# A change to a kernel

A Trainium2 kernel in raw Bass. Each change is traced through the code before it is run; then its result is given, and at the end why.

## The inputs

From the reference program:

~~~python
kernel_name = 'mk_seq_preln_d1_jaxref_r4_6cd3c4'
_drawn_inputs = setup_inputs
def setup_inputs(seed: int=0):
    np.random.seed(seed)
    _w = jnp.asarray
    def _L0_attn_setup():
        import jax, jax.numpy as jnp
        import numpy as np
        D_MODEL = 512
        N_QUERY = 4
        N_HEAD = 8
        D_HEAD = D_MODEL // (N_QUERY * N_HEAD)
        D_KV = D_HEAD * N_HEAD
        BATCH, SEQ = (2, 512)
        key = jax.random.key(seed)
        ks = jax.random.split(key, 5)
        w_scale = 1.0 / np.sqrt(D_MODEL).astype(np.float32)
        x = jax.random.normal(ks[0], (BATCH, SEQ, D_MODEL), jnp.float32)
        Wq = jax.random.normal(ks[1], (D_MODEL, D_MODEL), jnp.float32) * w_scale
        Wk = jax.random.normal(ks[2], (D_KV, D_MODEL), jnp.float32) * w_scale
        Wv = jax.random.normal(ks[3], (D_KV, D_MODEL), jnp.float32) * w_scale
        memory = jax.random.normal(ks[4], (D_KV, D_KV), jnp.float32) * 0.02
        memory_norm = jnp.ones((D_KV, 1), jnp.float32)
        memory_weight = jnp.ones((1,), jnp.float32)
        return dict(x=x, Wq=Wq, Wk=Wk, Wv=Wv, memory=memory, memory_norm=memory_norm, memory_weight=memory_weight)
    _L0_attn_in = _L0_attn_setup()
    def _L0_ffn_setup():
        import jax, jax.numpy as jnp
        import numpy as np
        _FP8_DTYPE = jnp.float8_e4m3fn
        _FP8_MAX = 448.0
        key = jax.random.key(seed)
        k_x, k_w = jax.random.split(key)
        B, S, IN, OUT = (2, 2048, 512, 512)
        x = jax.random.normal(k_x, (B, S, IN), dtype=jnp.float32)
        w_f32 = jax.random.normal(k_w, (OUT, IN), dtype=jnp.float32) * 0.02
        weight = w_f32.astype(_FP8_DTYPE)
        weight_scale = jnp.asarray(1.5, dtype=jnp.float32)
        input_scale = jnp.asarray(0.75, dtype=jnp.bfloat16)
        return {'x': x, 'weight': weight, 'weight_scale': weight_scale, 'input_scale': input_scale}
    _L0_ffn_in = _L0_ffn_setup()
    _d = {'L0_attn_x': _L0_attn_in['x'], 'L0_attn_Wq': _L0_attn_in['Wq'], 'L0_attn_Wk': _L0_attn_in['Wk'], 'L0_attn_Wv': _L0_attn_in['Wv'], 'L0_attn_memory': _L0_attn_in['memory'], 'L0_attn_memory_norm': _L0_attn_in['memory_norm'], 'L0_attn_memory_weight': _L0_attn_in['memory_weight'], 'L0_ffn_weight': _L0_ffn_in['weight'], 'L0_ffn_weight_scale': _L0_ffn_in['weight_scale'], 'L0_ffn_input_scale': _L0_ffn_in['input_scale']}
    _x0 = _d['L0_attn_x']
    _d['L0_attn_x'] = jax.random.normal(jax.random.fold_in(jax.random.key(seed), 1), (2, 2048, 512), dtype=_x0.dtype)
    del _x0
    return _d
def setup_inputs(seed=0):
    import zlib
    import numpy as np
    out = dict(_drawn_inputs(seed))
    spreads = {'L0_attn_memory_norm': (1.0, 0.2)}
    factors = {'L0_attn_Wk': 2.805, 'L0_attn_Wv': 2.705}
    for name, (base, spread) in spreads.items():
        noise = np.random.default_rng([zlib.crc32(name.encode()), seed]).standard_normal(out[name].shape)
        drawn = base * np.exp(spread * noise) if base else spread * noise
        out[name] = jnp.asarray(drawn.astype(out[name].dtype))
    for name, factor in factors.items():
        out[name] = (out[name] * factor).astype(out[name].dtype)
    return out
~~~

## The kernel

This version passes the check below. Parts that the changes do not touch are left out, as marked.

~~~python
import math
from contextlib import ExitStack
import concourse.bass as bass
import numpy as np
from concourse import mybir
from concourse.alu_op_type import AluOpType as ALU
F32 = mybir.dt.float32
BF16 = mybir.dt.bfloat16
F32R = mybir.dt.float32r
I32 = mybir.dt.int32
U8 = mybir.dt.uint8
ACT = mybir.ActivationFunctionType
AX = mybir.AxisListType
P = 128
BATCH, SEQ, DM = 2, 2048, 512
HEADS, QG, DH = 8, 4, 16
KV = HEADS * DH
CH = 512
CPB = SEQ // CH
NG = BATCH * CPB
TPC = CH // P
KT = DM // P
NT = NG * TPC
ST = SEQ // P
VW = 32
SPLIT = 3
NORM_COPIES = VW // HEADS
Q_PART = (0, 0, 0, 1, 1, 2)
# ... lines 29 to 35 stand in the diff
LN_EPS = 1e-5
FP8_MAX = 448.0
ONE_FREE, TWO_FREE, THREE_FREE = 1, 2, 3
EARLY_UNITS = 2
# ... lines 40 to 43 left out
LATE_TILE = ST - 1
RING = 3
LATE_AT = (5, 7)
UNIT_TILE = [0, 0, LATE_TILE] + [j for j in range(1, LATE_TILE) for _ in range(2)]
UNIT_HALF = [0, 1, 0] + [h for j in range(1, LATE_TILE) for h in range(2)]
UNITS = len(UNIT_TILE)
LAST_UNIT = {j: u for u, j in enumerate(UNIT_TILE)}
# ... lines 51 to 53 left out
LAST_HEAD = NG * HEADS - 1
# ... lines 55 to 58 left out
PREFETCH_FROM = CPB + 2
PASSES = ((0, 0), (1, 0), (0, 1))
V_STRIP = QG + 1
STRIPS = [(c, o) for c in range(NG) for o in range(QG + 1 + (c < NG - 2))] + [(NG - 2, V_STRIP), (NG - 1, V_STRIP)]
STRIP_NUMBER = {co: s for s, co in enumerate(STRIPS)}
# ... lines 64 to 66 left out
TURN_AFTER = (3, 2)
# ... lines 68 to 78 left out
DECODE_STEPS = 8
# ... lines 80 to 83 left out
WEIGHT_TURN_AT = (22, 24, 26, 28)
def attention_ffn(nc, x, Wq, Wk, Wv, memory, memory_norm, memory_weight, weight, weight_scale, input_scale, out,
# ... lines 86 to 91 stand in the diff
            return ctx.enter_context(nc.sbuf_tensor(name, shape, dt))
        def sem(name):
            return ctx.enter_context(nc.semaphore(name))
        ps = ctx.enter_context(nc.psum_tensor("ps", [P, 8, 512], F32))
# ... lines 96 to 108 left out
        q_st = sb("q_st", [P, 2, QG * CH], BF16)
        k_st = sb("k_st", [P, 2, SEQ], BF16)
        v_st = sb("v_st", [P, 2, ST, VW], F32)
        wqT = sb("wqT", [P, KT, DM], F32R)
        wkT = sb("wkT", [P, KT, KV], F32R)
        wvT = sb("wvT", [P, KT, KV], F32R)
        rden = sb("rden", [P, QG, TPC], F32)
        mem_aug = sb("mem_aug", [P, KV + 1], F32)
        parts = sb("parts", [P, QG + 1, SPLIT, CH], BF16)
        q_sq = sb("q_sq", [P, QG, CH], BF16)
        k_sq = sb("k_sq", [P, CH], BF16)
        v_tiles = sb("v_tiles", [P, 2, HEADS, TPC, VW], F32)
        tile_work = [parts[:, :, :, :].rearrange("p o i s -> p (o i s)")[:, i * 2 * CH:(i + 1) * 2 * CH].bitcast(F32) for i in range(3)]
# ... lines 122 to 141 left out
        guard_rows = sb("guard_rows", [P, SPLIT, CH], BF16)
# ... lines 143 to 172 left out
        gm_parts = gm_space[:, 2 * P:2 * P + SPLIT * P].rearrange("p (i s) -> p i s", i=SPLIT)
# ... lines 174 to 191 left out
        x_loaded = [sem(f"x_loaded{i}") for i in range(2)]
# ... lines 193 to 206 left out
        w_split = sem("w_split")
# ... lines 208 to 210 left out
        stats_ready = sem("stats_ready")
# ... lines 212 to 219 left out
        proj_ready = sem("proj_ready")
        part1_ready = sem("part1_ready")
# ... lines 222 to 224 left out
        parts_stored = [sem(f"parts_stored{i}") for i in range(QG + 1)]
# ... lines 226 to 232 left out
        v_taken = sem("v_taken")
# ... lines 234 to 249 left out
        early_scores = sem("early_scores")
        keys_summed = sem("keys_summed")
        widest_ready = sem("widest_ready")
        guard_stored = sem("guard_stored")
        gm_loaded = sem("gm_loaded")
# ... lines 255 to 259 left out
        gm_stored = sem("gm_stored")
        operands_loaded = [sem(f"operands_loaded{i}") for i in range(2)]
# ... lines 262 to 285 left out
        def _(sp):
            def load_x(c, par):
# ... lines 288 to 294 stand in the diff
                sp.sem_inc(v_stored[par], 16)
            sp.sem_inc(y_stored, 16)
            sp.sem_inc(gm_stored, 16)
            sp.sem_inc(xqT_loaded, SIXTEEN_FREE)
            sp.sem_inc(x_loaded[0], 16)
# ... lines 300 to 307 left out
            sp.dma_start(mem_aug[:, 0:KV], memory).then_inc(small_loaded, 16)
            sp.dma_start(mem_aug[:, KV:KV + 1], memory_norm).then_inc(small_loaded, 16)
# ... lines 310 to 313 left out
            sp.dma_start(k_st[ROWS:AUG, :, :].rearrange("r a (c s) -> r (a c) s", s=CH),
                         ones_row[0:SPLIT, :].unsqueeze(1).to_broadcast([SPLIT, 2 * SEQ // CH, CH])).then_inc(key_ones_loaded, 16)
            def store_parts(c, par):
# ... lines 317 to 325 stand in the diff
                    if o < QG:
# ... lines 327 to 344 stand in the diff
                        sp.wait_ge(sigma_stored[0], 32)
                        sp.wait_ge(proj_ready, STRIP_NUMBER[c, QG - 1] + 1)
# ... lines 347 to 352 left out
                sp.wait_ge(v_tile_ready, c + 1 + ONE_FREE)
                sp.dma_start(v_dst(c), v_tiles[:, par, :, :, :].rearrange("p h t w -> p h (t w)")).then_inc(v_stored[par], 16)
# ... lines 355 to 386 stand in the diff
                sp.dma_start(v_st[:, par, :, :].rearrange("p (c t) w -> p c (t w)", c=CPB), v_src((g // CPB) * CPB, h))\
# ... lines 388 to 408 stand in the diff
                sp.wait_ge(early_scores, EARLY_UNITS)
                for par in range(2):
                    sp.wait_ge(operands_loaded[par], 16 * HEAD_LOADS)
# ... lines 412 to 426 stand in the diff
                sp.wait_ge(v_stored[par], 16 * (NG // 2 + 1))
            def load_block(g, h):
                n = g * HEADS + h
                par = h % 2
# ... lines 431 to 437 stand in the diff
                load_block(0, h)
            def store_chunk(g):
                sp.wait_ge(y_ready, (g + 1) * TPC + ONE_FREE)
                sp.dma_start(out_tiles[:, bass.ds(g * TPC, TPC), :], y_out[:, :, :]).then_inc(y_stored, 16)
            def turn_tile(tile):
                sp.wait_ge(xq_ready, tile + 1)
                sp.wait_ge(y_ready, tile + ONE_FREE)
                sp.sem_inc(turn_begun, 1)
                for k in range(KT):
                    sp.dma_start(xqT[:, k, :], xq_now[:, k * P:k * P + P], transpose=True).then_inc(xqT_loaded, 16)
            for h in range(HEADS):
# ... lines 449 to 451 left out
            with sp.Fori(2, NG) as g:
                for h in range(HEADS):
# ... lines 454 to 464 left out
        def _(pool_e):
# ... lines 466 to 473 left out
            pool_e.affine_select(out=blocks, in_=blocks, compare_op=ALU.is_ge, fill=0.0, base=0,
                                 pattern=[[0, QG], [-DH, HEADS], [0, NORM_COPIES]], channel_multiplier=1).then_inc(zeros_set, 1)
            pool_e.wait_ge(zeros_set, 4)
            pool_e.affine_select(out=blocks, in_=blocks, compare_op=ALU.is_ge, fill=0.0, base=DH - 1,
                                 pattern=[[0, QG], [DH, HEADS], [0, NORM_COPIES]], channel_multiplier=-1).then_inc(consts_set, 1)
# ... lines 479 to 481 left out
            pool_e.memset(v_tiles[:, :, :, :, DH:VW], 0.0).then_inc(zeros_set, 1)
            pool_e.wait_ge(zeros_set, 5)
            pool_e.memset(v_tiles[:, :, :, :, DH:DH + 1], 1.0).then_inc(ones_set, 1)
# ... lines 485 to 504 left out
            def chunk(c, par, last, first_guard=False):
                for o in range(QG + 1):
                    i = c * (QG + 1) + o
                    if o == 3 and first_guard:
                        pool_e.wait_ge(sq_ready, i)
                        bound_roots(0)
                        pool_e.wait_ge(bound_root, 1)
                    if last and o == QG:
                        continue
                    pool_e.wait_ge(part1_ready, i + 1)
                    if o < QG:
                        if c >= 1:
                            pool_e.wait_ge(n2_ready, 2 * c - 1)
                        squares = q_sq[:, o, :]
                    else:
                        if c >= 1:
                            pool_e.wait_ge(n2_ready, 2 * c)
                        squares = k_sq[:, :]
                    pool_e.tensor_tensor(squares, parts[:, o, 0, :], parts[:, o, 0, :], ALU.mult).then_inc(sq_ready, 1)
                if c + 2 < NG:
                    rstd_of(c + 2, par)
                    normalise(c + 2, par)
# ... lines 527 to 530 left out
            for c in range(NG):
                chunk(c, c % 2, c == NG - 1, first_guard=c == CPB)
# ... lines 533 to 541 left out
        def _(act):
# ... lines 543 to 546 left out
            act.sem_inc(v_tile_ready, ONE_FREE)
            act.sem_inc(probs_ready, THREE_FREE)
# ... lines 549 to 551 left out
            def copy_weight(j):
                act.wait_ge(w_turned, j + 1)
                turned = ps[:, WEIGHT_BANK[j], :]
                if j < KT:
                    dst, src = wqT[:, :, j * P:j * P + P], turned.rearrange("p (k o) -> p k o", k=KT)
                else:
                    dst, src = (wkT, wvT)[j - KT][:, :, :].rearrange("p k o -> p (k o)"), turned
                act.activation(dst, src, ACT.Copy, scale=SCALE / EXP_UNIT if j == KT else 1.0).then_inc(w_copied, 1)
            for j in range(KT):
                copy_weight(j)
            def copy_x_high(c, par, ks):
                if c >= 2:
                    act.wait_ge(proj_ready, STRIP_NUMBER[c - 2, V_STRIP] + 1)
                for k in ks:
                    act.wait_ge(tp_ready, c * KT + k + 1)
# ... lines 567 to 573 stand in the diff
                act.activation(neg[:, o % 2, :], bank(c, o), ACT.Relu, scale=-1.0).then_inc(neg_ready, 1)
                if i >= 2:
# ... lines 576 to 578 left out
            def second_part(c, o):
                i = c * (QG + 1) + o
                act.wait_ge(rest_ready, i + 1)
                act.activation(parts[:, o, 1, :], bank(c, o), ACT.Copy).then_inc(part2_ready, 1)
            def square_keys(c):
                act.wait_ge(proj_ready, STRIP_NUMBER[c, QG] + 1)
                act.wait_ge(n2_ready, 2 * c)
                act.activation(k_sq[:, :], bank(c, QG), ACT.Square).then_inc(sq_ready, 1)
            def take_v(c):
                act.wait_ge(proj_ready, STRIP_NUMBER[c, V_STRIP] + 1)
                act.wait_ge(v_turned, c)
                act.activation(v_turn[:, :], bank(c, V_STRIP), ACT.Copy).then_inc(v_taken, 1)
            def copy_v(c, par):
# ... lines 592 to 594 left out
                act.activation(v_tiles[:, par, :, :, 0:DH], v_bank[c].rearrange("p (t h d) -> p h t d", t=TPC, h=HEADS),
                               ACT.Copy, scale=w_dot).then_inc(v_tile_ready, 1)
            def chunk(c, par):
                for o in range(QG + 1):
                    first_part(c, o)
                    if o < QG:
                        exp_neg(c, o)
                    if o > 0:
                        second_part(c, o - 1)
                    elif c == 0:
                        for j in (KT, KT + 1):
                            copy_weight(j)
                        act.wait_ge(small_loaded, 80)
                        act.activation(e_neg, mem_w, ACT.Exp, scale=-1.0).then_inc(e_neg_ready, 1)
                    else:
# ... lines 610 to 618 stand in the diff
                for o in range(QG + 1):
                    if o == QG:
                        square_keys(c)
# ... lines 622 to 630 stand in the diff
            copy_x_high(0, 0, range(KT))
            for c in range(NG - 1):
                chunk(c, c % 2)
            last_chunk(NG - 1, (NG - 1) % 2)
            for n in range(LAST_HEAD):
                for u in range(UNITS):
                    unit = n * UNITS + u
                    j, half_u = UNIT_TILE[u], UNIT_HALF[u]
                    held = late_probs if j == LATE_TILE else probs[:, j % RING, :]
                    act.wait_ge(scores_ready, unit + 1)
                    act.activation(held[:, half_u * 2 * CH:half_u * 2 * CH + 2 * CH],
# ... lines 642 to 656 left out
        def _(pe):
# ... lines 658 to 668 left out
            def turn_xn(c, ks):
                pe.wait_ge(xn_ready, c + 1)
                if c == 1:
                    pe.wait_ge(xn_rest_ready, 1)
                for k in ks:
                    if c > 0:
                        pe.wait_ge(x_low_ready, c * KT + max(k - 1, 0))
                    for t in range(TPC):
                        last = pe.transpose(turn_bank(c, k)[:, t * P:t * P + P], xn[:, t, k * P:k * P + P], ident[:, :])
                    last.then_inc(tp_ready, 1)
            def query_norms(c):
                pe.wait_ge(sq_ready, c * (QG + 1) + QG)
                pe.wait_ge(n2_used, 2 * c + 1)
                for o in range(QG):
                    rows = slice(VW * o, VW * o + VW)
# ... lines 684 to 690 left out
            def mean_key_norm(b):
                pe.wait_ge(k_mean_ready, b + 1)
                pe.matmul(k_norm[b], head_ones[:, :], k_mean_sq[:, b:b + 1], start=True, stop=True).then_inc(k_mean_norm, 1)
# ... lines 694 to 701 left out
            def bank_free(c, o):
# ... lines 703 to 708 left out
                if held_o == V_STRIP:
                    pe.wait_ge(v_taken, held_c + 1)
                else:
                    pe.wait_ge(part3_ready, held_c * (QG + 1) + held_o + 1)
            def project(c, par, o, ks=range(KT)):
                for k in ks:
                    for p in range(len(PASSES)):
                        last = product(c, par, o, k, p)
                if KT - 1 in ks:
                    last.then_inc(proj_ready, 1)
            def first_of_chunk(c, par):
# ... lines 720 to 726 left out
                last.then_inc(proj_ready, 1)
            def turn_v(c):
                pe.wait_ge(v_taken, c + 1)
# ... lines 730 to 734 left out
            def chunk(c, par, first_guard=False):
                for o in range(QG + 1):
                    bank_free(c, o)
                    if c == 0:
# ... lines 739 to 744 stand in the diff
                        if c == 0:
                            for j in (KT, KT + 1):
                                turn_weight(j)
                        else:
                            key_norms(c - 1)
                            turn_v(c - 1)
                    if first_guard and o == 2:
                        pe.wait_ge(v_tile_ready, c + 1)
                        mean_key_norm(0)
                    if c == 0 and o == TURN_AFTER[0]:
# ... lines 755 to 768 stand in the diff
                    if o == 0:
                        first_of_chunk(c, par)
                    else:
                        project(c, par, o)
# ... lines 773 to 775 left out
                project(c, par, QG, range(KT - 1))
                query_norms(c)
                project(c, par, QG, range(KT - 1, KT))
# ... lines 779 to 789 stand in the diff
                for b in range(BATCH):
                    last = pe.transpose(ranges_turned[:, b, :], bound[:, 6, b:b + 1], ident[:, :])
                last.then_inc(ranges_ready, 1)
                project(c, par, V_STRIP, range(KT - 1, KT))
            turn_xn(0, range(KT))
            for c in range(NG - 1):
                chunk(c, c % 2, first_guard=c == CPB)
            last_chunk(NG - 1, (NG - 1) % 2)
            def strip(dst, par, j, q):
                for c in range(P // VW):
                    keys = j * P + c * VW
                    last = pe.matmul(dst[VW * c:VW * c + VW, :], k_st[0:AUG, par, keys:keys + VW],
                                     q_st[0:AUG, par, q * CH:q * CH + CH], start=True, stop=True)
                return last
            def unit_scores(unit, par, j, half_u):
# ... lines 805 to 819 stand in the diff
                with pe.Fori(0, NG * HEADS) as n:
                    pe.wait_ge(gm_loaded, n * (16 * QK_LOADS) + 16 * QK_LOADS)
                    for u in range(QG * TPC):
                        pe.wait_ge(gm_scores_used, n * (QG * TPC) + u + ONE_FREE)
                        for c4 in range(CPB):
                            last = pe.matmul(ps[:, c4, :], q_st[0:ROWS, 0, u * P:u * P + P],
                                             k_st[0:ROWS, 0, c4 * CH:c4 * CH + CH], start=True, stop=True)
                        last.then_inc(gm_scores, 1)
# ... lines 828 to 834 stand in the diff
                pe.sem_inc(scores_ready, 1)
            pe.wait_ge(v_tile_ready, NG)
            pe.wait_ge(part3_ready, NG * (QG + 1))
            def scores(n, par, u):
                unit = n * UNITS + u
                if unit < EARLY_UNITS:
                    return
                pe.wait_ge(probs_ready, unit - SLOTS + 1 + THREE_FREE)
                unit_scores(unit, par, UNIT_TILE[u], UNIT_HALF[u]).then_inc(scores_ready, 1)
# ... lines 844 to 851 left out
            def weigh(n, par, j, held, places, first, last_tile):
                by_place = held.rearrange("p (i c s) -> p c i s", c=P // VW, s=VW)
                for c in range(P // VW):
                    last = pe.matmul(acc[par][VW * c:VW * c + VW, :].rearrange("v (i s) -> v i s", s=VW)[:, places, :],
                                     v_st[:, par, j, :], by_place[:, c, places, :], start=first, stop=last_tile)
                return last
            def weigh_v(n, par, j):
                weigh(n, par, j, probs[:, j % RING, :], slice(0, QG * TPC), j == 0, j == LATE_TILE - 1).then_inc(pv_done, 1)
            def weigh_late(n, par, half_t):
                middle = QG * TPC // 2
                if half_t == 0:
                    weigh(n, par, LATE_TILE, late_probs, slice(0, middle), False, False)
                else:
                    pe.wait_ge(late_ready, n + 1)
                    weigh(n, par, LATE_TILE, late_probs, slice(middle, 2 * middle), False, False).then_inc(pv_done, 1)
# ... lines 867 to 901 left out
            def head(n):
                par, trip = n % 2, n // 2
                ffn = trip - HEADS // 2
                pe.wait_ge(operands_loaded[par], (trip + 1) * 16 * HEAD_LOADS)
# ... lines 906 to 931 left out
            def last_scores(v):
# ... lines 933 to 936 left out
                for x in range(2):
                    for c in range(P // VW):
                        keys = (2 * pair + x) * P + c * VW
# ... lines 940 to 961 left out
            pe.wait_ge(operands_loaded[1], (LAST_HEAD // 2 + 1) * 16 * HEAD_LOADS)
# ... lines 963 to 995 left out
        def _(dve):
            dve.sem_inc(am_used, ONE_FREE)
            dve.sem_inc(acc_read, TWO_FREE)
            dve.sem_inc(n2_used, ONE_FREE)
            dve.sem_inc(gm_scores_used, ONE_FREE)
            dve.sem_inc(y_ready, ONE_FREE)
            def statistics(c):
                for t in range(TPC):
                    if c == 0:
                        dve.wait_ge(x_tile_loaded[t], 16)
                    last = dve.bn_stats(stats[:, t, :], resid[:, bass.ds(c * TPC + t, 1), :].rearrange("p a d -> p (a d)"))
                last.then_inc(stats_ready, 1)
            def mean_and_variance(par):
                for t in range(TPC):
                    last = dve.bn_aggr(moments[:, par, t, :], stats[:, t, :])
                last.then_inc(moments_ready, 1)
            def normalise(c, tiles, done):
# ... lines 1013 to 1017 left out
                last.then_inc(done, 1)
            def split_weight(j):
                dve.wait_ge(w_copied, j + 1)
                turned = ps[:, WEIGHT_BANK[j], :]
                if j < KT:
                    high, low = (w[:, :, j * P:j * P + P] for w in (wqT, wq_low))
                    dve.tensor_tensor(low, turned.rearrange("p (k o) -> p k o", k=KT), high.bitcast(F32), ALU.subtract)\
                        .then_inc(w_split, 1)
                else:
                    high, low = (w[:, :, :].rearrange("p k o -> p (k o)") for w in ((wkT, wk_low), (wvT, wv_low))[j - KT])
                    dve.scalar_tensor_tensor(low, turned, SCALE / EXP_UNIT if j == KT else 1.0, high.bitcast(F32),
                                             ALU.mult, ALU.subtract).then_inc(w_split, 1)
            def split_x(c, par, k):
                dve.wait_ge(x_high_ready, c * KT + k + 1)
                dve.tensor_tensor(x_low[:, par, k, :], turn_bank(c, k), x_high[:, par, k, :].bitcast(F32), ALU.subtract)\
                    .then_inc(x_low_ready, 1)
            statistics(0)
            dve.wait_ge(stats_ready, 1)
# ... lines 1036 to 1039 left out
            for k in range(KT // 2):
                split_x(0, 0, k)
            split_weight(2)
            split_x(0, 0, 2)
            split_weight(3)
            split_x(0, 0, 3)
            dve.wait_ge(x_loaded[1], 16)
            statistics(1)
            dve.wait_ge(stats_ready, 2)
            mean_and_variance(1)
            def weights_of_memory():
# ... lines 1051 to 1056 left out
                dve.tensor_scalar(mem_aug[:, 0:KV], mem_aug[:, 0:KV], w_mem, None, ALU.mult).then_inc(scal, 1)
# ... lines 1058 to 1061 left out
            def last_part(c, o):
                i = c * (QG + 1) + o
                dve.wait_ge(part2_ready, i + 1)
                dve.tensor_tensor(parts[:, o, 2, :], bank(c, o), parts[:, o, 1, :], ALU.subtract).then_inc(part3_ready, 1)
            def largest_norm(c, of_keys):
                dve.wait_ge(n2_ready, 2 * c + of_keys + 1)
                dve.tensor_reduce(norm2[:, c:c + 1, of_keys], n2, AX.X, ALU.max).then_inc(n2_used, 1)
            def decode_weight(a):
                first = a * DECODE_STEPS
                mag, sign, twice = tile_work
# ... lines 1072 to 1078 stand in the diff
                dve.wait_ge(dec, first + 2)
                dve.tensor_tensor(mag, mag, sign, ALU.subtract).then_inc(dec, 1)
                dve.wait_ge(dec, first + 3)
                dve.tensor_scalar(mag.bitcast(I32), mag, 960.0, 2.0 ** 20, ALU.add, ALU.mult).then_inc(dec, 1)
                dve.wait_ge(dec, first + 4)
                dve.tensor_scalar(twice, mag, 2.0, -2.0 ** -6, ALU.mult, ALU.add).then_inc(dec, 1)
                dve.wait_ge(dec, first + 5)
                dve.tensor_tensor(mag, mag, twice, ALU.min).then_inc(dec, 1)
                dve.tensor_scalar(sign, sign, -2.0 / 128.0, 1.0, ALU.mult, ALU.add).then_inc(dec, 1)
                dve.wait_ge(dec, first + 7)
                dve.tensor_tensor(w_val[:, a, :], mag, sign, ALU.mult).then_inc(dec, 1)
            def guard_sums(b):
                dve.wait_ge(n2_used, (b + 1) * CPB * 2 + ONE_FREE)
                dve.wait_ge(keys_summed, (b + 1) * CPB)
                chunks, step = slice(b * CPB, (b + 1) * CPB), b * GUARD_STEPS
# ... lines 1094 to 1104 left out
            def guard_range(b):
                dve.wait_ge(bound_root, b + 1)
                dve.tensor_tensor(bound[:, 6, b:b + 1], bound[:, 4, b:b + 1], bound[:, 5, b:b + 1], ALU.add).then_inc(range_ready, 1)
# ... lines 1108 to 1123 left out
            def fill_guard_rows(b):
                dve.wait_ge(gd, (b + 1) * GUARD_STEPS)
# ... lines 1126 to 1132 stand in the diff
            def add_sigma(c, o):
                dve.wait_ge(epos_ready, c * QG + o + 1)
                dve.wait_ge(sigma_stored[o], 16 * (c + 1))
# ... lines 1136 to 1162 stand in the diff
                        sum_keys(c)
                    rest(c, o)
                    if o >= 1:
                        last_part(c, o - 1)
                    elif c > 0:
                        largest_norm(c - 1, 1)
                    if c == 0 and o == 0:
                        for j in (KT, KT + 1):
# ... lines 1171 to 1207 stand in the diff
            dve.wait_ge(widest_ready, 1)
            dve.tensor_scalar(wide[0:1, :], widest[0:1, :], GUARD_LIMIT, None, ALU.is_gt).then_inc(wide_ready, 1)
# ... lines 1210 to 1215 left out
            with dve.If(bound_too_wide):
                with dve.Fori(0, NG * HEADS) as n:
                    for u in range(QG * TPC):
                        dve.wait_ge(gm_scores, n * (QG * TPC) + u + 1)
                        dve.tensor_reduce(row_max[:, u:u + 1], ps[:, 0:CPB, :], AX.XY, ALU.max).then_inc(gm_scores_used, 1)
                    dve.wait_ge(gm_turned, n + 1)
                    turned = ps[0:QG * TPC, 6, 0:P]
                    dve.tensor_scalar(gm_parts[:, 0, :], turned, -1.0, None, ALU.mult).then_inc(gm_step, 1)
                    dve.wait_ge(gm_step, n * 3 + 1)
                    dve.scalar_tensor_tensor(gm_rest[:, :], turned, -1.0, gm_parts[:, 0, :], ALU.mult, ALU.subtract)\
                        .then_inc(gm_step, 1)
                    dve.wait_ge(gm_step, n * 3 + 2)
# ... lines 1228 to 1234 stand in the diff
                    dve.tensor_scalar(late_x[:, d * CH:d * CH + CH], acc[1 - par], LOWEST, None, ALU.max).then_inc(late_taken, 1)
                dve.wait_ge(late_taken, n * LATE + LATE)
# ... lines 1237 to 1247 left out
                dve.scalar_tensor_tensor(late_probs[:, LATE * CH:2 * LATE * CH], late_p, POWER[0], late_z, ALU.add, ALU.mult)\
                    .then_inc(late_ready, 1)
            def add_head(n, par, g, h):
# ... lines 1251 to 1253 left out
                dve.reciprocal(rden[:, :, :], by_token[:, :, :, DH]).then_inc(rden_ready, 1)
                dve.wait_ge(rden_ready, n + 1)
                dve.tensor_tensor(head_out[:, :, :, :], by_token[:, :, :, 0:DH],
                                  rden[:, :, :].unsqueeze(3).to_broadcast([P, QG, TPC, DH]), ALU.mult)\
                    .then_inc(head_out_ready, 1)
                dve.wait_ge(head_out_ready, n + 1)
                cols = resid[:, bass.ds(g * TPC, TPC), :].rearrange("p t (q f) -> p q t f", q=QG)[:, :, :, bass.ds(h * DH, DH)]
                dve.tensor_tensor(cols, cols, head_out[:, :, :, :], ALU.add)
            def add_last_tile(t):
# ... lines 1263 to 1267 left out
                dve.reciprocal(rden[:, :, t], tile[:, :, DH]).then_inc(rden_ready, 1)
                dve.wait_ge(rden_ready, n + 1)
                dve.tensor_tensor(head_out[:, :, t, :], tile[:, :, 0:DH],
                                  rden[:, :, t].unsqueeze(2).to_broadcast([P, QG, DH]), ALU.mult).then_inc(head_out_ready, 1)
# ... lines 1272 to 1304 left out
            def add_memory(g, q, half_q):
                i = (g * QG + q) * 2 + half_q
                dve.wait_ge(am_ready, i + 1)
                dve.reciprocal(rnorm[:, :], am[:, :, KV]).then_inc(rnorm_ready, 1)
                dve.wait_ge(rnorm_ready, i + 1)
                for t in range(2):
                    row = resid[:, bass.ds(g * TPC + 2 * half_q + t, 1), bass.ds(q * KV, KV)].rearrange("p a d -> p (a d)")
                    last = dve.scalar_tensor_tensor(row, am[:, t, 0:KV], rnorm[:, t:t + 1], row, ALU.mult, ALU.add)
# ... lines 1313 to 1363 left out
def kernel(L0_attn_x, L0_attn_Wq, L0_attn_Wk, L0_attn_Wv, L0_attn_memory, L0_attn_memory_norm, L0_attn_memory_weight,
# ... lines 1365 to 1383 left out
    q_aug = nc.dram_tensor("q_aug", (NG * HEADS, ROWS, QG * CH), BF16, kind="Internal").ap()
    k_aug = nc.dram_tensor("k_aug", (NG * HEADS, ROWS, CH), BF16, kind="Internal").ap()
    v_aug = nc.dram_tensor("v_aug", (NG, HEADS, P, TPC * VW), F32, kind="Internal").ap()
    guard = nc.dram_tensor("guard", (NG * HEADS, SPLIT, QG * CH), BF16, kind="Internal").ap()
# ... lines 1388 to 1390 left out
~~~

## The check

Each version is built for the chip and then run in the instruction-level simulator with its race detector on. The run must end, and the outputs must be finite and agree with the reference within bounds. A version can fail by a data race, a semaphore race, a deadlock, NaN or inf, wrong values, a read of memory that it has not written, or a refusal by the build. The simulator fills memory that was never written with NaN and refuses most reads of bytes that still belong to an earlier tile.

## Change 1, to the kernel above

~~~diff
--- before.py
+++ after.py
@@ -29,7 +29,7 @@
 K_PART = (0, 1, 2, 0, 1, 0)
 TERMS = len(Q_PART)
 ROWS = TERMS * DH
-QK_LOADS = TERMS + SPLIT
+QK_LOADS = 7
 HEAD_LOADS = QK_LOADS + 2
 AUG = ROWS + SPLIT
 SCALE = DH ** -0.5
@@ -86,6 +86,10 @@
                   q_aug, k_aug, v_aug, guard):
     x_tiles = x.rearrange("(t p) d -> p t d", p=P)
     out_tiles = out.rearrange("(t p) d -> p t d", p=P)
+    q_parts = q_aug.rearrange("n r s -> (n r s)")[0:NG * KV * SPLIT * QG * CH]\
+        .rearrange("(c p i s) -> c p i s", c=NG, p=KV, i=SPLIT)
+    k_parts = k_aug.rearrange("n r s -> (n r s)")[0:NG * KV * SPLIT * CH].rearrange("(c p i s) -> c p i s", c=NG, p=KV, i=SPLIT)
+    guard_parted = guard.rearrange("n i s -> (n i s)").rearrange("(c o h i s) -> c o h i s", c=NG, o=QG, h=HEADS, i=SPLIT)
     sigma_kept = nc.dram_tensor("sigma_kept", (NG * QG, P, CH), F32, kind="Internal").ap()
     with ExitStack() as ctx:
         def sb(name, shape, dt):
@@ -288,7 +292,7 @@
                 sp.dma_start(resid[:, bass.ds(c * TPC, TPC), :], x_tiles[:, bass.ds(c * TPC, TPC), :])\
                     .then_inc(x_loaded[par], 16)
             for o in range(QG + 1):
-                sp.sem_inc(parts_stored[o], 16 * SPLIT)
+                sp.sem_inc(parts_stored[o], 16)
             for q in range(QG):
                 sp.sem_inc(sigma_stored[q], 16)
             for par in range(2):
@@ -317,9 +321,9 @@
                 if c == 0:
                     load_x(2, 0)
                 if c == PREFETCH_FROM:
-                    sp.wait_ge(guard_stored, 16 * CPB * SPLIT)
+                    sp.wait_ge(guard_stored, 16 * CPB)
                     for o in range(QG + 1):
-                        sp.wait_ge(parts_stored[o], 16 * SPLIT * (CPB + 1))
+                        sp.wait_ge(parts_stored[o], 16 * (CPB + 1))
                     for i in range(2):
                         sp.wait_ge(v_stored[i], 16 * (CPB // 2 + 1))
                 for o in range(QG + 1):
@@ -327,18 +331,13 @@
                         sp.wait_ge(sigma_ready, c * QG + o + 1)
                         sp.dma_start(sigma_kept[c * QG + o, :, :], sigma[:, o, :]).then_inc(sigma_stored[o], 16)
                     sp.wait_ge(part3_ready, c * (QG + 1) + o + 1)
-                    for i in range(SPLIT):
-                        rows = slice(i * DH, i * DH + DH)
-                        if o < QG:
-                            dst = q_aug[c * HEADS:(c + 1) * HEADS, rows, o * CH:o * CH + CH]
-                        else:
-                            dst = k_aug[c * HEADS:(c + 1) * HEADS, rows, :]
-                        sp.dma_start(dst, parts[:, o, i, :]).then_inc(parts_stored[o], 16)
+                    dst = q_parts[c, :, :, o * CH:o * CH + CH] if o < QG else k_parts[c, :, :, :]
+                    sp.dma_start(dst, parts[:, o, :, :]).then_inc(parts_stored[o], 16)
                     if o == 2 and c + 3 < NG:
                         sp.wait_ge(x_loaded[1 - par], 16 * ((c + 1) // 2) + 16)
                         load_x(c + 3, 1 - par)
-                    if c == CPB + 1 and o < CPB:
-                        store_guard(0, o)
+                    if c == CPB + 1 and o > 0:
+                        store_guard(0, o - 1)
                     if c == PREFETCH_FROM:
                         prefetch(o)
                     if c == NG - 1 and o == QG - 1:
@@ -355,32 +354,32 @@
             def store_guard(b, c):
                 sp.wait_ge(guard_rows_ready, (b + 1) * SPLIT)
                 n = (b * CPB + c) * HEADS
-                for i in range(SPLIT):
-                    sp.dma_start(guard[n:n + HEADS, i, :].rearrange("h (o s) -> o h s", o=QG),
-                                 guard_rows[0:P:NORM_COPIES, i, :]).then_inc(guard_stored, 16)
+                sp.dma_start(guard_parted[b * CPB + c, :, :, :, :].rearrange("o h i s -> (o h) i s"),
+                             guard_rows[0:P:NORM_COPIES, :, :]).then_inc(guard_stored, 16)
             def prefetch(o):
                 if o == 0:
                     load_qk(0, 0, 0, 0, operands_loaded[0])
                 elif o == 2:
-                    load_guard(0, 0, operands_loaded[0])
+                    load_guard(0, 0, 0, operands_loaded[0])
                 elif o == 3:
                     load_v(0, 0, 0)
             def v_dst(c):
                 return v_aug[bass.ds(c, 1), :, :, :].rearrange("a h p w -> p (a h) w")
             def load_qk(n, g, h, par, done):
-                for r in range(TERMS):
-                    sp.dma_start(q_st[r * DH:r * DH + DH, par, :],
-                                 q_aug[bass.ds(n, 1), Q_PART[r] * DH:Q_PART[r] * DH + DH, :].rearrange("a r s -> (a r) s"))\
-                        .then_inc(done, 16)
+                head = slice(h * DH, h * DH + DH)
+                wide_part = q_parts[bass.ds(g, 1), head, 0, :].rearrange("a d s -> (a d) s")
+                middle_part = q_parts[bass.ds(g, 1), head, 1, :].to_broadcast([2, DH, QG * CH])
+                sp.dma_start(q_st[0:SPLIT * DH, par, :], wide_part.unsqueeze(1).to_broadcast([DH, SPLIT, QG * CH])).then_inc(done, 16)
+                sp.dma_start(q_st[SPLIT * DH:5 * DH, par, :], middle_part).then_inc(done, 16)
+                sp.dma_start(q_st[5 * DH:ROWS, par, :], q_parts[bass.ds(g, 1), head, 2, :].rearrange("a d s -> (a d) s"))\
+                    .then_inc(done, 16)
                 b4 = (g // CPB) * CPB
-                first = 0
-                for rows in (SPLIT * DH, 2 * DH, DH):
-                    sp.dma_start(k_st[first:first + rows, par, :].rearrange("r (c s) -> r c s", c=CPB), k_src(b4, h, rows))\
-                        .then_inc(done, 16)
-                    first += rows
-            def k_src(b4, h, rows):
-                return k_aug[bass.ds(b4 * HEADS, CPB * HEADS), 0:rows, :]\
-                    .rearrange("(c h) r s -> h r c s", c=CPB)[h, :, :, :]
+                keys = k_parts[bass.ds(b4, CPB), head, :, :]
+                sp.dma_start(k_st[0:SPLIT * DH, par, :].rearrange("r (c s) -> r c s", c=CPB),
+                             keys.rearrange("c d i s -> (d i) c s")).then_inc(done, 16)
+                for first, i in ((SPLIT, 0), (SPLIT + 1, 1), (SPLIT + 2, 0)):
+                    sp.dma_start(k_st[first * DH:first * DH + DH, par, :].rearrange("r (c s) -> r c s", c=CPB),
+                                 keys[:, :, i, :].rearrange("c d s -> d c s")).then_inc(done, 16)
             def load_sigma(i):
                 sp.dma_start(sigma_st, sigma_kept[bass.ds(i, 1), :, :].rearrange("a p s -> (a p) s")).then_inc(sigma_loaded, 16)
             def load_v(g, h, par):
@@ -388,21 +387,21 @@
                     .then_inc(operands_loaded[par], 16)
             def v_src(b4, h):
                 return v_aug[bass.ds(b4, CPB), h, :, :].rearrange("c p w -> p c w")
-            def load_guard(n, par, done):
-                sp.dma_start(q_st[ROWS:AUG, par, :], guard[bass.ds(n, 1), :, :].rearrange("a i s -> (a i) s"))\
-                    .then_inc(done, 16)
+            def load_guard(g, h, par, done):
+                sp.dma_start(q_st[ROWS:AUG, par, :].rearrange("i (o s) -> i o s", o=QG),
+                             guard_parted[bass.ds(g, 1), :, h, :, :].rearrange("a o i s -> (a i) o s")).then_inc(done, 16)
             for c in range(NG):
                 store_parts(c, c % 2)
             for o in range(QG + 1):
-                sp.wait_ge(parts_stored[o], 16 * SPLIT * (NG + 1))
+                sp.wait_ge(parts_stored[o], 16 * (NG + 1))
             for q in range(QG):
                 sp.wait_ge(sigma_stored[q], 16 * (NG + 1))
             load_qk(1, 0, 1, 1, operands_loaded[1])
-            load_guard(1, 1, operands_loaded[1])
+            load_guard(0, 1, 1, operands_loaded[1])
             load_v(0, 1, 1)
             for c in range(CPB):
                 store_guard(1, c)
-            sp.wait_ge(guard_stored, 16 * NG * SPLIT)
+            sp.wait_ge(guard_stored, 16 * NG)
             sp.wait_ge(wide_ready, 1)
             bound_too_wide = sp.value_load(wide[0:1, 0:1], min_val=0, max_val=1)
             with sp.If(bound_too_wide):
@@ -412,15 +411,16 @@
                 with sp.Fori(0, NG) as g:
                     for h in range(HEADS):
                         n = g * HEADS + h
-                        sp.wait_ge(gm_stored, 16 * n + 16)
+                        sp.wait_ge(gm_stored, 16 * QG * n + 16)
                         load_qk(n, g, h, 0, gm_loaded)
                         sp.wait_ge(gm_split, n + 1)
-                        sp.dma_start(guard[bass.ds(n, 1), :, :].rearrange("a i (u p) -> u (a i) p", p=P),
-                                     gm_parts[:, :, :]).then_inc(gm_stored, 16)
-                sp.wait_ge(gm_stored, 16 * (NG * HEADS + 1))
+                        for o in range(QG):
+                            sp.dma_start(guard_parted[bass.ds(g, 1), o, h, :, :].rearrange("a i (t p) -> t (a i) p", p=P),
+                                         gm_parts[o * TPC:(o + 1) * TPC, :, :]).then_inc(gm_stored, 16)
+                sp.wait_ge(gm_stored, 16 * QG * NG * HEADS + 16)
                 load_qk(0, 0, 0, 0, gm_loaded)
                 for h in range(2):
-                    load_guard(h, h, gm_loaded)
+                    load_guard(0, h, h, gm_loaded)
                 sp.wait_ge(gm_loaded, 16 * QK_LOADS * (NG * HEADS + 1) + 32)
             store_v(NG - 1, 1)
             for par in range(2):
@@ -431,7 +431,7 @@
                 sp.wait_ge(pv_done, (n - 1) * ST)
                 load_qk(n, g, h, par, operands_loaded[par])
                 load_v(g, h, par)
-                load_guard(n, par, operands_loaded[par])
+                load_guard(g, h, par, operands_loaded[par])
                 if par == 0:
                     load_sigma(g * QG + h // 2)
             for h in range(2, HEADS):
@@ -567,7 +567,7 @@
                     act.activation(x_high[:, par, k, :], turn_bank(c, k), ACT.Copy).then_inc(x_high_ready, 1)
             def first_part(c, o):
                 act.wait_ge(proj_ready, STRIP_NUMBER[c, o] + 1)
-                act.wait_ge(parts_stored[o], 16 * SPLIT * (c + 1))
+                act.wait_ge(parts_stored[o], 16 * (c + 1))
                 act.activation(parts[:, o, 0, :], bank(c, o), ACT.Copy).then_inc(part1_ready, 1)
             def exp_neg(c, o):
                 i = c * QG + o
@@ -610,9 +610,11 @@
                         copy_v(c - 1, 1 - par)
                     if o == TURN_AFTER[c > 0]:
                         copy_x_high(c + 1, 1 - par, range(KT // 2))
-                    elif o == TURN_AFTER[c > 0] + 1:
+                    if c > 0 and o == QG:
                         copy_x_high(c + 1, 1 - par, range(KT // 2, KT))
                 second_part(c, QG)
+                if c == 0:
+                    copy_x_high(c + 1, 1 - par, range(KT // 2, KT))
                 if c < NG - 2:
                     take_v(c)
             def last_chunk(c, par):
@@ -622,9 +624,10 @@
                     first_part(c, o)
                     if o < QG:
                         exp_neg(c, o)
-                    if o > 0:
+                    if 0 < o < QG:
                         second_part(c, o - 1)
                 take_v(c - 1)
+                second_part(c, QG - 1)
                 second_part(c, QG)
                 copy_v(c - 1, 1 - par)
                 take_v(c)
@@ -739,6 +742,10 @@
                         pe.wait_ge(w_split, o + 1)
                     if o == 0:
                         first_of_chunk(c, par)
+                    elif c == NG - 2 and o == QG:
+                        project(c, par, o, range(KT - 1))
+                        turn_xn(c + 1, range(KT // 2, KT))
+                        project(c, par, o, range(KT - 1, KT))
                     else:
                         project(c, par, o)
                     if o == 0:
@@ -755,14 +762,15 @@
                         pe.wait_ge(w_split, KT + 2)
                     if o == TURN_AFTER[c > 0]:
                         turn_xn(c + 1, range(KT // 2))
-                    elif o == TURN_AFTER[c > 0] + 1:
-                        turn_xn(c + 1, range(KT // 2, KT))
+                if 0 < c < NG - 2:
+                    turn_xn(c + 1, range(KT // 2, KT))
                 query_norms(c)
                 if c < NG - 2:
                     bank_free(c, V_STRIP)
+                    project(c, par, V_STRIP, range(KT - 1))
                     if c == 0:
-                        pe.wait_ge(w_split, KT + 2)
-                    project(c, par, V_STRIP)
+                        turn_xn(c + 1, range(KT // 2, KT))
+                    project(c, par, V_STRIP, range(KT - 1, KT))
             def last_chunk(c, par):
                 for o in range(QG):
                     bank_free(c, o)
@@ -779,11 +787,11 @@
                 bank_free(c - 1, V_STRIP)
                 project(c - 1, 1 - par, V_STRIP, range(1))
                 key_norms(c)
-                project(c - 1, 1 - par, V_STRIP, range(1, KT))
+                project(c - 1, 1 - par, V_STRIP, range(1, KT - 1))
+                mean_key_norm(1)
+                project(c - 1, 1 - par, V_STRIP, range(KT - 1, KT))
                 bank_free(c, V_STRIP)
-                project(c, par, V_STRIP, range(1))
-                mean_key_norm(1)
-                project(c, par, V_STRIP, range(1, 2))
+                project(c, par, V_STRIP, range(2))
                 turn_v(c - 1)
                 project(c, par, V_STRIP, range(2, KT - 1))
                 pe.wait_ge(range_ready, 2)
@@ -805,15 +813,15 @@
                 for x in range(2):
                     last = strip(sc[unit % SLOTS][:, x, :], par, j, 2 * half_u + x)
                 return last
-            def score_early_units():
-                for u in range(EARLY_UNITS):
-                    unit_scores(u, 0, UNIT_TILE[u], UNIT_HALF[u]).then_inc(early_scores, 1)
+            def score_early(u):
+                unit_scores(u, 0, UNIT_TILE[u], UNIT_HALF[u]).then_inc(early_scores, 1)
             pe.wait_ge(key_ones_loaded, 16)
             pe.wait_ge(operands_loaded[0], 16 * HEAD_LOADS)
-            pe.wait_ge(v_taken, NG)
+            score_early(0)
             pe.wait_ge(wide_ready, 1)
             bound_too_wide = pe.value_load(wide[0:1, 0:1], min_val=0, max_val=1)
-            score_early_units()
+            pe.wait_ge(v_taken, NG)
+            score_early(1)
             turn_v(NG - 1)
             with pe.If(bound_too_wide):
                 pe.wait_ge(part3_ready, NG * (QG + 1))
@@ -828,7 +836,8 @@
                     pe.wait_ge(gm_scores_used, n * (QG * TPC) + QG * TPC + ONE_FREE)
                     pe.transpose(ps[0:QG * TPC, 6, 0:P], row_max[:, :], ident[:, :]).then_inc(gm_turned, 1)
                 pe.wait_ge(gm_loaded, 16 * QK_LOADS * (NG * HEADS + 1) + 32)
-                score_early_units()
+                for u in range(EARLY_UNITS):
+                    score_early(u)
                 pe.wait_ge(early_scores, 2 * EARLY_UNITS)
             for u in range(EARLY_UNITS):
                 pe.wait_ge(early_scores, u + 1)
@@ -1072,7 +1081,7 @@
                 if a == 0:
                     dve.wait_ge(w8_loaded, 16)
                     for o in range(QG + 1):
-                        dve.wait_ge(parts_stored[o], 16 * SPLIT * (NG + 1))
+                        dve.wait_ge(parts_stored[o], 16 * (NG + 1))
                 dve.tensor_copy(mag, w8[:, a, :].bitcast(U8)).then_inc(dec, 1)
                 dve.wait_ge(dec, first + 1)
                 dve.tensor_scalar(sign, mag, 128.0, 128.0, ALU.is_ge, ALU.mult).then_inc(dec, 1)
@@ -1126,7 +1135,7 @@
                 if b == 0:
                     dve.wait_ge(ones_set, 2)
                 else:
-                    dve.wait_ge(guard_stored, 16 * CPB * SPLIT)
+                    dve.wait_ge(guard_stored, 16 * CPB)
                 for i in range(SPLIT):
                     dve.tensor_scalar(guard_rows[:, i, :], ones_row[:, :], guard_parts[:, b, i:i + 1], None, ALU.mult)\
                         .then_inc(guard_rows_ready, 1)
@@ -1136,27 +1145,30 @@
                 dve.scalar_tensor_tensor(sigma[:, o, :], epos[:, o % 2, :], -1.0, bank(c, o),
                                          ALU.add, ALU.max).then_inc(sigma_ready, 1)
             def sum_keys(c):
-                i = c * (QG + 1) + QG
-                dve.wait_ge(part1_ready, i + 1)
+                dve.wait_ge(proj_ready, STRIP_NUMBER[c, QG] + 1)
                 dve.tensor_reduce(k_sum[:, c:c + 1], bank(c, QG), AX.X, ALU.add).then_inc(keys_summed, 1)
             def rest(c, o):
                 i = c * (QG + 1) + o
                 here = bank(c, o)
                 dve.wait_ge(part1_ready, i + 1)
                 dve.tensor_tensor(here, here, parts[:, o, 0, :], ALU.subtract).then_inc(rest_ready, 1)
-            def chunk(c, par, first_guard=False):
+            def take_statistics(c, par):
+                dve.wait_ge(x_loaded[par], (c - 2 - par) * 8 + 32)
+                statistics(c)
+                dve.wait_ge(stats_ready, c + 1)
+                mean_and_variance(par)
+            def chunk(c, par, second_batch):
+                if 0 < c < NG - 2:
+                    take_statistics(c + 2, par)
                 for o in range(QG + 1):
-                    if o == TURN_AFTER[c > 0] + 1:
+                    if c == 0 and o == QG - 1:
+                        take_statistics(2, 0)
+                    if o == QG - 1:
                         for k in range(KT // 2):
                             split_x(c + 1, 1 - par, k)
-                    elif o == TURN_AFTER[c > 0] + 2:
+                    if o == QG and c == NG - 2:
                         for k in range(KT // 2, KT):
                             split_x(c + 1, 1 - par, k)
-                    if o == QG - 1 and c + 2 < NG:
-                        dve.wait_ge(x_loaded[par], (c - par) * 8 + 32)
-                        statistics(c + 2)
-                        dve.wait_ge(stats_ready, c + 3)
-                        mean_and_variance(par)
                     if o < QG:
                         add_sigma(c, o)
                     else:
@@ -1171,37 +1183,46 @@
                             split_weight(j)
                         normalise(1, range(TPC // 2, TPC), xn_rest_ready)
                         weights_of_memory()
-                    if first_guard:
+                    if second_batch == 0:
                         if o == 0:
                             guard_sums(0)
                         elif o == 2:
                             guard_products(0)
                         elif o == 3:
                             guard_range(0)
+                    elif second_batch == 1:
+                        if o == 0:
                             guard_value(0)
+                        elif o == 1:
                             fill_guard_rows(0)
+                largest_norm(c, 0)
+                if 0 < c < NG - 2:
+                    for k in range(KT // 2, KT):
+                        split_x(c + 1, 1 - par, k)
                 last_part(c, QG)
                 if c == 0:
                     for k in range(KT // 2, KT):
                         split_x(c + 1, 1 - par, k)
-                largest_norm(c, 0)
             def last_chunk(c):
                 for o in range(QG):
                     add_sigma(c, o)
-                    rest(c, o)
+                    if o < QG - 1:
+                        rest(c, o)
+                    else:
+                        largest_norm(c, 0)
+                        sum_keys(c)
                     if o >= 1:
                         last_part(c, o - 1)
                     if o == 1:
                         largest_norm(c - 1, 1)
-                largest_norm(c, 0)
-                sum_keys(c)
                 largest_norm(c, 1)
                 guard_sums(1)
                 guard_products(1)
+                rest(c, QG - 1)
+                guard_range(1)
                 rest(c, QG)
-                guard_range(1)
             for c in range(NG - 1):
-                chunk(c, c % 2, first_guard=c == CPB)
+                chunk(c, c % 2, c - CPB)
             last_chunk(NG - 1)
             dve.wait_ge(ranges_ready, 1)
             dve.tensor_reduce(widest[0:1, :], ranges_turned, AX.XY, ALU.max).then_inc(widest_ready, 1)
@@ -1228,7 +1249,7 @@
                     dve.tensor_copy(gm_parts[:, 1, :], gm_rest[:, :]).then_inc(gm_step, 1)
                     dve.wait_ge(gm_step, n * 3 + 3)
                     dve.tensor_tensor(gm_parts[:, 2, :], gm_rest[:, :], gm_parts[:, 1, :], ALU.subtract).then_inc(gm_split, 1)
-                dve.wait_ge(gm_stored, 16 * (NG * HEADS + 1))
+                dve.wait_ge(gm_stored, 16 * QG * NG * HEADS + 16)
             def late_exps(n, par):
                 for d in range(LATE):
                     dve.wait_ge(late_scores, n * LATE + d + 1)
~~~

### Trace

1. Hunks in order.
- `QK_LOADS = 7` (was 9), so `HEAD_LOADS` = 9.
- New DRAM views `q_parts`, `k_parts`, `guard_parted`.
- `parts_stored` pre-increment and all its waits lose `SPLIT`; one store per strip.
- `store_guard`: one DMA, issued at `o > 0`; `guard_stored` waits rescaled.
- `load_qk`: 3 q DMAs, 4 k DMAs, new row order; `load_guard` takes (g, h).
- Wide-bound branch: 4 stores per head on `gm_stored`.
- ACT: second `copy_x_high` half moved; `second_part(c, QG-1)` moved behind `take_v(c-1)`.
- PE: second `turn_xn` half moved; `mean_key_norm(1)` earlier; `score_early(0)` ahead of the `v_taken` and `wide_ready` waits.
- DVE: `sum_keys` waits on `proj_ready` rather than `part1_ready`; statistics, `split_x`, guard steps and `last_chunk` reordered.

2. View sizes. `q_aug` holds 64·96·2048 elements; `q_parts` takes 8·128·3·2048, half. `k_parts` likewise. `guard` 64·3·2048 = 8·4·8·3·512. All in bounds; every element of the q and k views is written by the strip stores.

3. Row pairing. k rows 0:48 come from `(d i)`; the merge is legal since d steps 3·512 and i steps 512. q rows 0:48 are `[DH, SPLIT, ...]` broadcast of part 0, so row (d, i) pairs q0[d] with k_i[d]. q rows 48:80 are part 1 twice, [2, DH]; k rows 48:64 part 0, 64:80 part 1. Rows 80:96 pair q2 with k0. The six terms match `Q_PART`/`K_PART`. DMA count 3 + 1 + 3 = 7 = `QK_LOADS`; plus v and guard gives 9.

4. Guard layout. Source `guard_rows[0:P:4]` gives 32 partitions ordered (o h), as before; destination `(o h) i s`. `load_guard` reads `(a i) o s` into `i (o s)`. Consistent. `o > 0` gives o = 1..4, chunks 0..3, all four stores, 64 = `16 * CPB`. `fill_guard_rows(0)` now runs at DVE chunk 5, o = 1. SP waits for it at c = 5, o = 1 after `part3_ready` of strip (5,1). The fill waits only on `gd` and `ones_set`, nothing from SP, so no cycle.

5. `parts_stored[o]`: starts at 16; `first_part(c, o)` needs 16(c+1), i.e. c stores landed; the next store needs that strip's `part3_ready`, so one DMA is in flight per semaphore. Final value 16·9. Clean.

6. `gm_stored`: pre-increment 16, then 64 per head. Wait for n is 64n + 16: n = 0 gives 16, n = 1 gives 80, final 64·64 + 16. Exact totals.

7. `sum_keys(c)` in an ordinary chunk. ACT, at o = QG:
`act.wait_ge(proj_ready, STRIP_NUMBER[c, QG] + 1)`, wait on `parts_stored[4]`, then `act.activation(parts[:, o, 0, :], bank(c, o), ACT.Copy)`.
DVE, at o = QG: `dve.wait_ge(proj_ready, STRIP_NUMBER[c, QG] + 1)` then `tensor_reduce(k_sum, bank(c, QG), ...)`.
For c = 0, strip (0,4) has number 4; both engines are released by `proj_ready` ≥ 5. Does anything earlier on DVE order it behind ACT's copy? Before it stand `add_sigma(c,3)`, `rest(c,3)` (waits `part1_ready` ≥ i + 1 of strip 3) and `last_part(c,2)` (waits `part2_ready` of strip 2). ACT's order is first_part(3), exp_neg(3), second_part(2), first_part(4). The latest ACT event DVE has seen is second_part(2), directly in front of first_part(4). The old `part1_ready, i + 1` wait was the only printed line putting the reduce after that copy. In the other direction, first_part(4) waits on nothing from `keys_summed`. So ScalarE and VectorE read the same whole bank, all four quadrants, with no order between them, for c = 0 through 6. The Trainium skill, "PSUM — Partial Sum Buffer", states that two engines on one bank × quadrant raise `PSUM_COLLISION`, a ScalarE read against a VectorE read included, and that colliding reads return wrong data. This is a bank conflict, first at chunk 0.

8. `sum_keys(7)` in `last_chunk`. ACT runs `square_keys(7)` then `first_part(7, 4)`, both reading bank(7,4). DVE runs `largest_norm(c, 0)` then `sum_keys`, having seen only `epos_ready` of (7,3) and `n2_ready` ≥ 15. PE does `query_norms` before the last k step of strip QG, so `n2_ready` ≥ 15 precedes `proj_ready`. Again both engines start on the same count: the same conflict, now against `square_keys` too. The later write `rest(c, QG)` still waits `part1_ready`, so the overwrite itself is ordered.

9. Cycles in the ordinary chunk. DVE `largest_norm(c, 0)` needs `query_norms(c)`, which for 0 < c < 6 follows `turn_xn(c+1, 2..3)`. That needs `x_low_ready` ≥ (c+1)·4 + 1 and + 2, given by `split_x` k = 0, 1 at DVE o = 3. Satisfied. `query_norms` needs `sq_ready` of strips 0..3 from Pool, which need `part1_ready`. ACT's `copy_x_high(c+1, 2..3)` sits after first_part(4) and second_part(3), waiting on PE's turn. For c = 0, PE turns inside the V strip after `bank_free(0, V)`; the bank mapping is left out. DVE's `last_part(0,4)` needs second_part(0,4), which ACT issues before its moved copy. For c = 6, the turn falls before the last k step of strip QG and ACT copies after first_part(4); DVE's `split_x` k = 2, 3 precede `rest(6,4)` and need that copy, which needs second_part(3), thus `rest(6,3)`, already done. No cycle.

10. Removed `pe.wait_ge(w_split, KT + 2)` before V at c = 0: the printed context keeps the same wait at `o == TURN_AFTER[0]`, earlier in the chunk. Covered.

11. `take_statistics(c+2)` at chunk start overwrites `moments[:, par]`; one earlier reader is Pool's normalise of chunk c, which PE's `xn_ready` wait and the split chain place before DVE chunk c−1 ends. The `x_loaded` count (c−2−par)·8+32 with the shifted argument equals the old one.

12. Last chunk cycles. `largest_norm(7,1)` needs `key_norms(7)`, after `bank_free(6, V)`; `rest(7,3)` now comes after it. If the V strip of chunk 6 reuses the bank of (7,3), a cycle would follow; the mapping and `last_part(7,3)`'s place are left out. ACT's `take_v(6)` needs `mean_key_norm(1)`, thus `guard_sums(1)`, which needs nothing behind `take_v`. `guard_products(1)` then `rest(7,3)` then second_part(7,3): acyclic on the printed lines.

13. `score_early(0)` before `v_taken`: the banks of `sc[0]` are left out, so its overlap with live projection banks cannot be formed.

14. Weighing. Layout and counts hold. The one fault on printed lines is step 7: an unordered ScalarE read and VectorE read of bank(c, QG), structural in every chunk from 0. It is met before the undecided places of steps 12 and 13. Both accesses are reads, so the verdict depends on the detector counting read-read bank sharing as a conflict; the old wait on `part1_ready`, needless for data, suggests it does. The forecast is a data race.

Verdict before the run: it fails with a data race (chance of passing: 36 in 100).

### Result

The version failed with a data race.

~~~text
PsumBankConflict: PSUM bank conflict (core 0): DVE READ(ps) and the earlier Activation READ(ps) both use PSUM bank 5, partitions 0-31, and nothing orders them: the earlier instruction is Activation instruction #36 and engine DVE is only synchronized with Activation instructions through #35.
Prior Instruction I-1705 : ACT Activation wait:S[parts_stored4]>=16 out=[dt.bfloat16@parts_set+6144:[[7680, 128], [1, 512]]] in=[dt.float32@ps_set+2560:[[4096, 128], [1, 512]], 0, 1, 0] func=ActivationFunctionType.Copy  update:S[part1_ready]++1
Current Instruction I-31913 : DVE TensorReduce wait:S[proj_ready]>=5 out=[dt.float32@k_sum_set:[[8, 128], [1, 1]]] in=[dt.float32@ps_set+2560:[[4096, 128], [1, 512]]] op=AluOpType.add axis=AxisListType.X  update:S[keys_summed]++1
~~~

## Trying a fix

Step 7 found this fault: `sum_keys(0)`, released by `proj_ready` 5, and ACT #36, `first_part(0, 4)`, both read PSUM bank 5; DVE is synchronized only through ACT #35. `sum_keys` must wait for `part1_ready`, which also cures step 8's `sum_keys(7)`, because `square_keys(7)` precedes `first_part(7, 4)`.

~~~diff
--- before.py
+++ after.py
@@ -1146,5 +1146,5 @@
                                          ALU.add, ALU.max).then_inc(sigma_ready, 1)
             def sum_keys(c):
-                dve.wait_ge(proj_ready, STRIP_NUMBER[c, QG] + 1)
+                dve.wait_ge(part1_ready, c * (QG + 1) + QG + 1)
                 dve.tensor_reduce(k_sum[:, c:c + 1], bank(c, QG), AX.X, ALU.add).then_inc(keys_summed, 1)
             def rest(c, o):
~~~

The count is 5(c + 1), so each reduce follows ACT's copy of the same bank. In the last chunk, `first_part(7, 4)` needs `second_part(7, 2)`, whose `rest(7, 2)` already precedes `sum_keys(7)`, so the stronger wait closes no printed cycle. The later `rest` keeps ACT's second read behind the reduce. A hidden second fault remains possible, chiefly `score_early(0)` before `v_taken`, because its banks are left out. Chance of passing: 77 in 100.

The patched version passed the check.

The run confirms the restored order: the patched version passed in the simulator and was not run on a chip. It cures the fault and undoes one line of the change. It gives up only the early start of the reduce beside ScalarE's reads, which was the conflict. The risk named for `score_early(0)` rested on left-out bank lines and did not show. The patched run tested the change's other hunks together, none of them by itself.

## Why change 1 failed

The rule comes from the Trainium skill, "PSUM — Partial Sum Buffer": two engines on one bank × quadrant at once collide, reads against reads included. Before the change, `dve.wait_ge(part1_ready, i + 1)` in `sum_keys` kept VectorE off the bank until ScalarE's copy had completed, and in the last chunk until `square_keys` had too.

A chip would be harmed where the two reads overlap: that page reports `PSUM_COLLISION` with status 1004 and wrong data for colliding readers (not run here).

The trace in hindsight. Step 7 decided it, with the right pair, count and chunk. Two of its details are false. In chunk 0 `second_part(0, 2)` is not directly in front of `first_part(0, 4)`: the two `copy_x_high` copies stand between, and DVE has waited for them in `split_x`. The range "c = 0 through 6", repeated in step 14 as "every chunk from 0", takes in chunk 6 wrongly: there DVE runs `split_x(7, 1, k)` for k = 2, 3 ahead of `sum_keys(6)`, and its `x_high_ready` wait is met by copies that ScalarE issues after `first_part(6, 4)`, so that reduce is ordered. Chunks 0 to 5 and the last chunk had the conflict.

The result settles step 14's doubt: the detector counts a read against a read. Step 8's second conflict went unreported because chunk 0 comes first, and the same edit closes it.

Steps 9, 12 and 13 rested on the left-out bank mapping. Step 11 rested partly on the left-out body of Pool's `normalise`. The patched version differs from the failing one only in `sum_keys`, so the feared cycle over `rest(7,3)` and the overlap of `score_early(0)` did not occur in the simulator; that settles nothing about the chip.

To carry over. When a VectorE or ScalarE read or write of a PSUM bank loses its wait on another engine that uses the bank, check whether the old wait was what kept the two engines off that bank × quadrant together. A wait that the data does not need may be the bank guard.
